# A change to a kernel

A Trainium2 kernel in raw Bass. Each change is traced through the code before it is run; then its result is given, and at the end why.

## The inputs

From the reference program:

~~~python
kernel_name = 'mk_xattn_ffn_d2_seqx_r4_1ad2f1'
~~~

The reference program's inputs, by name, type and shape:

~~~text
x: float32 [32, 256, 256]
ctx_768: float32 [32, 77, 192]
L0_xattn_Wq: float32 [256, 1024]
L0_xattn_Wk: float32 [192, 1024]
L0_xattn_Wv: float32 [192, 1024]
L0_xattn_Wo: float32 [1024, 256]
L0_xattn_bo: float32 [256]
L0_ffn_w_gate: int32 [768, 256]
L0_ffn_w_up: int32 [768, 256]
L0_ffn_w_down: int32 [256, 768]
L1_xattn_Wq: float32 [256, 1024]
L1_xattn_Wk: float32 [192, 1024]
L1_xattn_Wv: float32 [192, 1024]
L1_xattn_Wo: float32 [1024, 256]
L1_xattn_bo: float32 [256]
L1_ffn_rhs: float32 [256, 256]
~~~

## The kernel

This version passes the check below. Parts that the changes do not touch are left out, as marked.

~~~python
from contextlib import ExitStack
import numpy as np
import concourse.bass as bass
from concourse import mybir
ALU = mybir.AluOpType
ACT = mybir.ActivationFunctionType
F32 = mybir.dt.float32
F32R = mybir.dt.float32r
F16 = mybir.dt.float16
I32 = mybir.dt.int32
AX_X = mybir.AxisListType.X
P = 128
HEADS, DH = 16, 64
UNITS = 4
HPU = HEADS // UNITS
PPU = HPU // 2
EPS = 1e-5
INT8_MAX = 127.0
MAGIC = 1.5 * 2.0 ** 23
def xattn_ffn_kernel(nc, x, ctx, wq0, wk0, wv0, wo0, bo0, w_gate, w_up, w_down,
                     wq1, wk1, wv1, wo1, bo1, rhs, out):
    B, NQ, D = x.shape
    NK, DC = ctx.shape[1], ctx.shape[2]
    INNER = HEADS * DH
    HID = w_gate.shape[0]
    QT = NQ // P
    KT = D // P
    MT = INNER // P
# ... lines 29 to 38 left out
    W_UP = 64.0
    Q_DOWN, O_DOWN = DH ** -0.5 / W_UP, 1.0 / W_UP
# ... lines 41 to 44 left out
    with stack:
        def sb(name, shape, dt, where=stack):
            return where.enter_context(nc.sbuf_tensor(name, shape, dt))
        def sem(name):
            return stack.enter_context(nc.semaphore(name))
# ... lines 50 to 60 left out
        wo_h = [sb(f"wo_h{l}", [P, MT, D], F16) for l in range(2)]
        wo_l = [sb(f"wo_l{l}", [P, MT, D], F16) for l in range(2)]
# ... lines 63 to 69 left out
        x_in, xn = (x_pair[:, i, :].rearrange("p (t d) -> p t d", d=D) for i in range(2))
        st1 = sb("st1", [P, QT, 6], F32)
        mv1 = sb("mv1", [P, QT, 2], F32)
        ve1 = sb("ve1", [P, QT], F32)
        rs1 = sb("rs1", [P, QT], F32)
        psum = stack.enter_context(nc.psum_tensor("psum", [P, 8, 512], F32))
# ... lines 76 to 109 left out
        s_x = sem("s_x")
        s_st, s_mv, s_ve, s_rs, s_xn = (sem(f"s_{a}") for a in ("st", "mv", "ve", "rs", "xn"))
# ... lines 112 to 186 left out
        with nc.Block() as block:
            @block.sync
            def _(sp):
# ... lines 190 to 202 left out
                sp.sem_inc(s_sk, SK)
                sp.sem_inc(s_sv, SV)
# ... lines 205 to 231 left out
                sp.dma_start(x_in, x[0].rearrange("(t p) d -> p t d", p=P)).then_inc(s_x, 16)
# ... lines 233 to 237 left out
            def _(pool):
# ... lines 239 to 245 left out
                for j in range(4, 8):
# ... lines 247 to 254 left out
                    pool.tensor_tensor(lo, kv_raw[j][0:rows, :], hi[0:rows, :].bitcast(F32),
                                       ALU.subtract).then_inc(s_kp, 1)
# ... lines 257 to 285 left out
                pool.wait_ge(s_mv, QT)
                pool.tensor_tensor(ve1[:, :], mv1[:, :, 1], eps[:, :], ALU.add).then_inc(s_ve, 1)
# ... lines 288 to 341 left out
            def _(dve):
                def kv_low(j):
                    _, hi, lo, rows = kv_items[j]
                    dve.wait_ge(s_kh, j + 1)
                    dve.tensor_tensor(lo, kv_raw[j][0:rows, :], hi[0:rows, :].bitcast(F32), ALU.subtract).then_inc(s_kl, 1)
                def split_group(i, par):
                    dve.wait_ge(s_ch, 3 * i + 1)
                    dve.tensor_tensor(c0l[par][:, :], psum[:, 0, 0:GRP], c0h[par][:, :].bitcast(F32),
                                      ALU.subtract).then_inc(s_cl, 1)
                    dve.wait_ge(s_ch, 3 * i + 3)
                    dve.tensor_tensor(c1[par][DCR:P, :], psum[DCR:P, 1, 0:GRP], c1t[DCR:P, :].bitcast(F32),
                                      ALU.subtract).then_inc(s_cl, 1)
                def low_tile(i, j, l, kind, a, b):
                    rows, cols, place = kv_place(kind, a, b)
                    dve.wait_ge(s_kvh, i * KVT + j + 1)
                    dve.tensor_tensor(place(1), psum[0:rows, 2 + j % RING, 0:cols], place(0),
                                      ALU.subtract).then_inc(s_kvf, 1)
# ... lines 359 to 376 left out
                def qo_low(k):
                    _, hi, lo, scale = qo_items[k]
                    dve.wait_ge(s_wh, k + 1)
                    dve.scalar_tensor_tensor(out=lo, in0=qo_raw[k % 3], scalar=scale,
                                             in1=hi, op0=ALU.mult, op1=ALU.subtract).then_inc(s_wl, 1)
                def scales_of_rhs():
                    dve.wait_ge(s_rt, 1)
                    rt = psum[:, 0, :].rearrange("p (t d) -> p t d", d=D)
                    dve.tensor_reduce(r_amax[:, :], rt, AX_X, ALU.max, apply_absolute_value=True).then_inc(s_rq, 1)
                    dve.wait_ge(s_rq, 1)
                    dve.tensor_scalar(r_scale[:, :], r_amax[:, :], 1e-12, 1.0 / INT8_MAX, ALU.max,
                                      ALU.mult).then_inc(s_rq, 1)
                    dve.wait_ge(s_rq, 2)
                    dve.reciprocal(r_inv[:, :], r_scale[:, :]).then_inc(s_rq, 1)
# ... lines 391 to 395 left out
                def round_rhs():
                    dve.wait_ge(s_rq, 5)
                    dve.tensor_scalar(r_q2, r_q, -INT8_MAX, MAGIC, ALU.max, ALU.add).then_inc(s_rq, 1)
                    dve.wait_ge(s_rq, 6)
                    dve.tensor_scalar(r_q, r_q2, MAGIC, None, ALU.subtract).then_inc(s_rq, 1)
                def spread_scale(t):
# ... lines 402 to 405 left out
                    dve.tensor_scalar(r_sp, ident[:, :], 0.0, r_scale[:, t:t + 1], ALU.mult, ALU.add).then_inc(s_rq, 1)
# ... lines 407 to 429 left out
                dve.wait_ge(s_x, 16)
                for t in range(QT):
                    dve.bn_stats(st1[:, t, :], x_in[:, t, :]).then_inc(s_st, 1)
                dve.wait_ge(s_st, QT)
                for t in range(QT):
                    dve.bn_aggr(mv1[:, t, :], st1[:, t, :]).then_inc(s_mv, 1)
                dve.wait_ge(s_rs, 1)
                for t in range(QT):
                    dve.tensor_scalar(xn[:, t, :], x_in[:, t, :], mv1[:, t, 0:1], rs1[:, t:t + 1],
                                      ALU.subtract, ALU.mult).then_inc(s_xn, 1)
            @block.tensor
            def _(pe):
# ... lines 442 to 448 left out
                def tile_product(i, par, j, l, kind, a, b):
# ... lines 450 to 456 left out
                    h0, l0, h1 = c0h[par], c0l[par], c1[par]
# ... lines 458 to 462 left out
                    else:
                        w = slice(b * 512, (b + 1) * 512)
                        ts = slice(SUB[a][0], SUB[a][0] + rows)
                        terms = [(h0[:, ts], kf_h[2][l][:, w]), (l0[:, ts], kf_h[2][l][:, w]),
                                 (h0[:, ts], kf_l[2][l][:, w]), (h1[:, ts], kf_h[3][l][:, w]),
                                 (h1[:, ts], kf_l[3][l][:, w])]
                    for q, (lhsT, r) in enumerate(terms):
                        last = pe.matmul(o, lhsT, r, start=(q == 0), stop=(q == len(terms) - 1))
                    last.then_inc(s_kv, 1)
                pe.sem_inc(s_kvf, RING)
                pe.wait_ge(s_z, 7)
                turn_group(0)
                def group(i, par):
                    pe.wait_ge(s_cl, 2 * i + 2)
                    for j, tile in enumerate(kv_tiles()):
# ... lines 478 to 508 left out
                for j, tile in enumerate(kv_tiles()):
# ... lines 510 to 522 left out
        xT_h = sb("xT_h", [P, KT, NQ], F16)
        xT_l = sb("xT_l", [P, KT, NQ], F16)
        kb = [sb(f"kb{g}", [P, 2, HALF, 2 * NK], F16) for g in range(2)]
        vb = [sb(f"vb{g}", [NK, 2, 2 * HPU * DH], F16) for g in range(2)]
        qT_h = [sb(f"qT_h{i}", [P, PPU, NQ], F16) for i in range(2)]
        qT_l = [sb(f"qT_l{i}", [P, PPU, NQ], F16) for i in range(2)]
        nmax = [sb(f"nmax{i}", [P, QT, HPU], F32) for i in range(2)]
        ex = [sb(f"ex{i}", [P, QT, HPU, NK], F32) for i in range(2)]
        den = [sb(f"den{i}", [P, QT, HPU], F32) for i in range(2)]
        rden = [sb(f"rden{i}", [P, QT, HPU], F32) for i in range(2)]
        pr = sb("pr", [P, QT, HPU, NK], F32)
        p16 = [sb(f"p16_{i}", [P, QT, 2, HPU, P], F16) for i in range(2)]
        pT = [sb(f"pT_{i}", [P, 2 * HPU, NQ], F16) for i in range(2)]
        oT_h = sb("oT_h", [P, PPU, NQ], F16)
        oT_l = sb("oT_l", [P, PPU, NQ], F16)
        x1 = sb("x1", [P, QT, D], F32)
        st2, st3 = (sb(f"st{i}", [P, QT, 6], F32) for i in (2, 3))
        mv2, mv3 = (sb(f"mv{i}", [P, QT, 2], F32) for i in (2, 3))
        rs2, rs3 = (sb(f"rs{i}", [P, QT], F32) for i in (2, 3))
        ve2, ve3 = (sb(f"ve{i}", [P, QT], F32) for i in (2, 3))
        nm = [sb(f"nm{i}", [P, QT], F32) for i in (1, 2, 3)]
        nmr = [sb(f"nmr{i}", [P, QT], F32) for i in (1, 2, 3)]
        yn = sb("yn", [P, QT, D], F32)
        x2 = sb("x2", [P, QT, D], F32)
        x2T_h = sb("x2T_h", [P, KT, NQ], F16)
        x2T_l = sb("x2T_l", [P, KT, NQ], F16)
        th = sb("th", [P, 2, NQ], F32)
        sg = sb("sg", [P, 2, NQ], F32)
        hf = sb("hf", [P, 2, NQ], F32)
        hT_h = sb("hT_h", [P, HC, NQ], F16)
        hT_l = sb("hT_l", [P, HC, NQ], F16)
        am = sb("am", [P, QT], F32)
        lsc = sb("lsc", [P, QT], F32)
        linv = sb("linv", [P, QT], F32)
        q_a = sb("q_a", [P, QT, D], F32)
        q_i = sb("q_i", [P, QT, D], F16)
        qiT = sb("qiT", [P, KT, NQ], F16)
        ya = sb("ya", [P, QT, D], F32)
        y = sb("y", [P, QT, D], F32)
        SC = psum[:, 0:2, 0:HPU * NK]
        OV = psum[:, 4, :].rearrange("p (a q) -> p a q", q=NQ)
        OA = psum[:, 5, :].rearrange("p (t d) -> p t d", d=D)
        RG = [psum[:, i, :].rearrange("p (a q) -> p a q", q=NQ) for i in (6, 7, 2, 3)]
        s_late = sem("s_late")
        s_lh, s_ll = sem("s_lh"), sem("s_ll")
        s_kb = [sem(f"s_kb{g}") for g in range(2)]
        s_vb = [sem(f"s_vb{g}") for g in range(2)]
        s_xr = sem("s_xr")
        s_y = sem("s_y")
        s_xt, s_xh, s_xl = sem("s_xt"), sem("s_xh"), sem("s_xl")
        s_q, s_qh, s_ql = sem("s_q"), sem("s_qh"), sem("s_ql")
# ... lines 574 to 580 stand in the diff
        s_oa = sem("s_oa")
        s_xb, s_x1 = sem("s_xb"), sem("s_x1")
        s_st2, s_mv2, s_x2 = (sem(f"s_{a}") for a in ("st2", "mv2", "x2"))
        s_st3, s_mv3, s_yn = (sem(f"s_{a}") for a in ("st3", "mv3", "yn"))
        s_stgo = [sem(f"s_stgo{i}") for i in range(3)]
        s_var = [sem(f"s_var{i}") for i in range(3)]
        s_inv = [sem(f"s_inv{i}") for i in range(3)]
        s_nmr = [sem(f"s_nmr{i}") for i in range(3)]
        s_ys, s_nl, s_ngo = sem("s_ys"), sem("s_nl"), sem("s_ngo")
        s_xt2, s_x2h, s_x2l = sem("s_xt2"), sem("s_x2h"), sem("s_x2l")
        s_g, s_th, s_sg, s_hf, s_hh, s_hl = (sem(f"s_{a}") for a in ("g", "th", "sg", "hf", "hh", "hl"))
        s_d, s_yd = sem("s_d"), sem("s_yd")
        s_am, s_ls, s_li, s_qa, s_qi = (sem(f"s_{a}") for a in ("am", "ls", "li", "qa", "qi"))
        s_yx, s_yq = sem("s_yx"), sem("s_yq")
# ... lines 595 to 600 left out
        def as_f16(bank):
            return bank[:, 0, :].bitcast(F16).rearrange("p (k q) -> p k q", q=NQ)
        def batch_of(ap, b):
            return ap[bass.ds(b, 1)].rearrange("o p t d -> (o p) t d")
        def layer_of(g):
            return None if g < 0 or g >= NB else g // B
        def uses(l3, l2, l1, l0, ln, lnn):
            out = []
            for u in range(UNITS):
                if l0 is not None and (u < 2 or ln is not None):
                    out.append(("q", u))
                if l2 == 0:
                    out += [[("gu", 1), ("gu", 2)], [("gu", 3)], [("gu", 5)], []][u]
                if u == 1:
                    if l2 == 1:
                        out.append(("turned_q", 0))
                    if l0 is not None and ln is not None:
                        out.append(("turned_x", 0))
                    if l2 == 0:
                        out.append(("gu", 4))
                    if l2 == 1:
                        out += [("down", 0), ("down", 1)]
                if u == 3:
                    if l1 == 0:
                        out.append(("turned_x2", 0))
                    if l2 == 0:
                        out += [("down", 0), ("down", 1)]
                    if l1 == 0:
                        out.append(("gu", 0))
            return out
        def released(use, h, l2):
            kind, k = use
            if kind == "q":
                return s_ql, UNITS * h + k + 3
            if kind == "turned_x":
                return s_xl, h + 2
            if kind == "turned_x2":
                return s_x2l, h
            if kind == "turned_q":
                return s_qe, h - 1 - B
            if kind == "gu":
                return s_hf, HC * (h - 1 if k == 0 else h - 2) + k + 1
            if l2 == 0:
                return s_yd, QT * (h - 2) + k + 1
            return s_ya, QT * (h - 2 - B) + k + 1
        kinds, gu0, place = {}, None, 1
        last_use = [(("q", 2), -1), (("q", 3), -1), (("turned_x", 0), -1), None]
        for h in range(NB + 2):
            ls = tuple(layer_of(h + d) for d in (-3, -2, -1, 0, 1, 2))
            plan = {}
# ... lines 651 to 664 left out
        def bodies(eng, body):
            def one(h, like):
                ls, plan, gu0 = kinds[like]
# ... lines 668 to 677 left out
        with nc.Block() as block:
            @block.sync
            def _(sp):
                def load_keys(g, at, l):
                    for a in range(2):
                        sp.dma_start(kb[g][a * DH:(a + 1) * DH, :, :, a * NK:(a + 1) * NK].rearrange(
                            "p r m k -> p (r m) k"),
                            keys_d[l][a * DH:(a + 1) * DH, g, :, bass.ds(at, NK)]).then_inc(s_kb[g], 16)
# ... lines 686 to 689 left out
                def turn_probabilities(n, i, t, p_free):
                    if p_free is not None:
                        sp.wait_ge(s_pv, p_free)
                        sp.sem_inc(s_pgo, 1)
                    sp.wait_ge(s_pl, QT * n + t + 1)
                    sp.sem_inc(s_pgo, 1)
                    sp.dma_start_transpose(pT[i][:, :, t * P:(t + 1) * P],
                                           p16[i][:, t, :, :, :].rearrange("p r h k -> p (r h k)")).then_inc(s_pt[i], 16)
# ... lines 698 to 707 left out
                sp.sem_inc(s_y, 16)
                sp.sem_inc(s_ys, 16)
# ... lines 710 to 713 left out
                def body(h, plan, like, gu0, l3, l2, l1, l0, ln, lnn):
# ... lines 715 to 726 left out
                    for u in range(UNITS):
# ... lines 728 to 731 left out
                        if l0 is not None and u == 0:
                            if l1 is not None:
                                sp.wait_ge(s_s, QT * n)
# ... lines 735 to 737 left out
                            load_values(0, at_own, l0)
                        if l3 == 0 and u == 0:
                            sp.wait_ge(s_yd, QT * (h - 2))
                            sp.dma_start(batch_of(y_dst[0], b_mid), y[:, :, :]).then_inc(s_y, 16)
                        if l3 == 0 and u == 1:
                            sp.wait_ge(s_yn, QT * (h - 2))
                            sp.dma_start(batch_of(n_dst, b_mid), yn[:, :, :]).then_inc(s_ys, 16)
                        if lnn == 0 and u == 1:
                            sp.wait_ge(s_xn, QT * (h + 2))
                            load_x(x_in[:, :, :], s_x, b_far, 0)
                        if l0 is not None and u == 2:
                            if ln is not None:
                                sp.wait_ge(s_s, QT * (n + 2))
                                load_keys(0, at_next, ln)
                            if l1 is not None:
                                sp.wait_ge(s_pv, n)
                            load_values(1, at_own, l0)
                        if lnn == 1 and u == 2:
                            sp.wait_ge(s_ys, 16 * (h + 4 - B))
                            sp.sem_inc(s_ngo, 1)
                            sp.wait_ge(s_xt, h + 2)
                            sp.dma_start(xn, batch_of(n_dst, b_far)).then_inc(s_nl, 16)
                        if u == 3 and l0 is not None:
                            if l0 == 1:
                                sp.wait_ge(s_y, 16 * (h + 2 - B))
                            if l1 is not None:
                                sp.wait_ge(s_x1, h)
                            load_x(x_res[:, :, :], s_xr, b_own, l0)
                        if like == 0 and u == 3:
                            load_late()
                        if u == 3 and l2 == 1:
                            sp.wait_ge(s_yq, h - 1 - B)
                            sp.dma_start(batch_of(y_dst[1], b_out), y[:, :, :]).then_inc(s_y, 16)
                bodies(sp, body)
                sp.wait_ge(s_y, 16 * (NB + 1))
            @block.tensor
            def _(pe):
# ... lines 775 to 780 left out
                def scores(n, u, k_need):
# ... lines 782 to 784 left out
                    for t in range(QT):
                        if not (isinstance(n, int) and n == 0):
                            pe.wait_ge(s_e, QT * (n - 1) + t + 1)
                        for a in range(PPU):
                            o = SC[:, t, a * 2 * NK:(a + 1) * 2 * NK]
                            ts = slice(t * P, (t + 1) * P)
                            for q, (w, part) in enumerate(((qT_h[i], 0), (qT_h[i], 1), (qT_l[i], 0))):
                                last = pe.matmul(o, w[:, a, ts], kb[u // 2][:, part, u % 2 * PPU + a, :], start=(q == 0),
                                                 stop=(q == 2))
                        last.then_inc(s_s, 1)
                def queries(u, l, o):
                    for a in range(PPU):
                        w = slice((u * PPU + a) * P, (u * PPU + a + 1) * P)
                        terms = [(ww, xx, k) for k in range(KT) for ww, xx in
                                 ((wq_h[l], xT_h), (wq_h[l], xT_l), (wq_l[l], xT_h))]
                        for q, (ww, xx, k) in enumerate(terms):
                            last = pe.matmul(o[:, a, :], ww[:, k, w], xx[:, k, :], start=(q == 0),
                                             stop=(q == len(terms) - 1))
                    last.then_inc(s_q, 1)
                def project(n, u, l):
                    pe.wait_ge(s_ol, n + 1)
                    for t in range(QT):
                        for a in range(PPU):
                            ts, k = slice(t * P, (t + 1) * P), u * PPU + a
                            for q, (oo, ww) in enumerate(((oT_h, wo_h[l]), (oT_l, wo_h[l]), (oT_h, wo_l[l]))):
                                first = u == 0 and t == 0 and a == 0 and q == 0
                                last = pe.matmul(OA[:, t, :], oo[:, a, ts], ww[:, k, :], start=first,
                                                 stop=(u == UNITS - 1 and a == PPU - 1 and q == 2),
                                                 skip_group_check=True)
                    if u == UNITS - 1:
                        last.then_inc(s_oa, 1)
                def weigh_values(n, u, v_need, p_need):
                    pe.wait_ge(s_vb[u // 2], v_need)
                    if not (isinstance(n, int) and n == 0):
                        pe.wait_ge(s_ol, n)
                    pe.wait_ge(s_pt[u % 2], p_need)
                    for a in range(PPU):
                        for q, (part, pp) in enumerate(((0, 0), (0, 1), (1, 0))):
                            for b in range(2):
                                hd = 2 * a + b
                                c = (u % 2 * HPU + hd) * DH
                                last = pe.matmul(OV[b * DH:(b + 1) * DH, a, :], vb[u // 2][:, part, c:c + DH],
                                                 pT[u % 2][0:NK, pp * HPU + hd, :], start=(q == 0), stop=(q == 2))
                    last.then_inc(s_pv, 1)
                def gate_up(c, o):
                    for a, w in ((0, wgT), (1, wuT)):
                        terms = [(k, xx) for k in range(KT) for xx in (x2T_h, x2T_l)]
                        for q, (k, xx) in enumerate(terms):
# ... lines 833 to 835 left out
                def down(t, o):
                    terms = [(c, hh) for c in range(HC) for hh in (hT_h, hT_l)]
                    for q, (c, hh) in enumerate(terms):
# ... lines 839 to 847 left out
                turn(RG[2], xn).then_inc(s_xt, 1)
                pe.wait_ge(s_xl, 1)
                queries(0, 0, RG[0])
                queries(1, 0, RG[1])
                def body(h, plan, like, gu0, l3, l2, l1, l0, ln, lnn):
                    n = UNITS * h
                    def bank(*use):
                        where, before = plan[use]
                        if before is not None:
                            d = before[1]
                            l2_then = kinds[like + d][0][1] if like + d >= 0 else None
                            pe.wait_ge(*released(before[0], h + d, l2_then))
                        return RG[where]
                    if like == B - 1:
                        pe.wait_ge(s_ll, len(late_items))
                    for u in range(UNITS):
                        two, three = (l0 if u >= d else l1 for d in (2, 3))
                        if l0 is not None:
                            scores(n + u, u, 32 * (h + 1))
                        if ("q", u) in plan:
                            if u == 2:
                                pe.wait_ge(s_xl, h + 2)
                            queries((u + 2) % UNITS, l0 if u < 2 else ln, bank("q", u))
                        if l2 == 1 and u == 1:
                            pe.wait_ge(s_qi, h - 1 - B)
# ... lines 873 to 882 stand in the diff
                            pe.wait_ge(*((s_xn, QT * (h + 2)) if ln == 0 else (s_nl, 16 * (h + 2 - B))))
                            turn(bank("turned_x", 0), xn).then_inc(s_xt, 1)
                        if two is not None:
                            weigh_values(n + u - 2, (u - 2) % UNITS, 16 * (h if u < 2 else h + 1),
# ... lines 887 to 892 stand in the diff
                                quantised(t, bank("down", t))
                        if l1 == 0 and u == 3:
                            pe.wait_ge(s_x2, QT * h)
                            turn(bank("turned_x2", 0), x2).then_inc(s_xt2, 1)
                        if l2 == 0 and u == 3:
                            pe.wait_ge(s_hl, HC * (h - 1))
                            for t in range(QT):
                                down(t, bank("down", t))
                        if l1 == 0 and u == 3:
                            pe.wait_ge(s_x2l, h)
                            gate_up(0, bank("gu", 0))
                bodies(pe, body)
            @block.scalar
            def _(act):
                def high(dst, src, scale=1.0):
                    return act.activation(dst, src, ACT.Copy, scale=scale)
                act.wait_ge(s_xt, 1)
                high(xT_h[:, :, :], RG[2]).then_inc(s_xh, 1)
                for i in range(2):
                    act.wait_ge(s_q, i + 1)
                    high(qT_h[i][:, :, :], RG[i], Q_DOWN).then_inc(s_qh, 1)
                def body(h, plan, like, gu0, l3, l2, l1, l0, ln, lnn):
                    n = UNITS * h
                    def bank(*use):
                        return RG[plan[use][0]]
                    def tanh_gate(c, b):
                        act.wait_ge(s_g, HC * b + c + 1)
                        act.activation(th[:, c % 2, :], bank("gu", c)[:, 0, :], ACT.Tanh,
                                       scale=G_SCALE).then_inc(s_th, 1)
                    def high_hidden(c):
                        act.wait_ge(s_hf, HC * (h - 2) + c + 1)
                        high(hT_h[:, c, :], hf[:, c % 2, :]).then_inc(s_hh, 1)
                    def exponentials(i, t):
                        for b in range(HPU):
                            last = act.activation(ex[i][:, t, b, :], SC[:, t, b * NK:(b + 1) * NK], ACT.Exp,
                                                  bias=nmax[i][:, t, b:b + 1], accum_out=den[i][:, t, b:b + 1])
                        last.then_inc(s_e, 1)
                    def normalise(dst, src, rs, nmr, s_done):
                        for t in range(QT):
                            act.activation(dst[:, t, :], src[:, t, :], ACT.Identity, scale=rs[:, t:t + 1],
# ... lines 933 to 988 stand in the diff
                            act.wait_ge(s_late, 16 * len(late_items))
                            act.activation(hi, late_raw[:, u, :], ACT.Copy, scale=scale).then_inc(s_lh, 1)
                bodies(act, body)
            @block.vector
            def _(dve):
                def low(dst, src, hi):
                    return dve.tensor_tensor(dst, src, hi, ALU.subtract)
                def low_q(i, src):
                    return dve.scalar_tensor_tensor(out=qT_l[i][:, :, :], in0=src, scalar=Q_DOWN, in1=qT_h[i][:, :, :],
                                                    op0=ALU.mult, op1=ALU.subtract)
                def statistics(src, st, mv, s_st_, s_go, s_mv_, g):
                    for t in range(QT):
                        dve.bn_stats(st[:, t, :], src[:, t, :]).then_inc(s_st_, 1)
                    dve.wait_ge(s_st_, QT * (g + 1))
                    dve.sem_inc(s_go, 1)
                    for t in range(QT):
                        dve.bn_aggr(mv[:, t, :], st[:, t, :]).then_inc(s_mv_, 1)
                dve.wait_ge(s_xh, 1)
                low(xT_l[:, :, :], RG[2], xT_h[:, :, :]).then_inc(s_xl, 1)
                dve.wait_ge(s_qh, 1)
                low_q(0, RG[0]).then_inc(s_ql, 1)
                dve.wait_ge(s_x, 32)
                statistics(x_in, st1, mv1, s_st, s_stgo[0], s_mv, 1)
                def body(h, plan, like, gu0, l3, l2, l1, l0, ln, lnn):
                    n = UNITS * h
                    def bank(*use):
                        return RG[plan[use][0]]
                    def hidden(c):
                        k = HC * (h - 2) + c
                        o = RG[gu0] if c == 0 else bank("gu", c)
                        dve.wait_ge(s_th, k + 1)
                        dve.scalar_tensor_tensor(out=sg[:, c % 2, :], in0=th[:, c % 2, :], scalar=1.0,
                                                 in1=o[:, 0, :], op0=ALU.add, op1=ALU.mult).then_inc(s_sg, 1)
# ... lines 1022 to 1024 left out
                        dve.scalar_tensor_tensor(out=hf[:, c % 2, :], in0=o[:, 1, :], scalar=HID_SCALE,
                                                 in1=sg[:, c % 2, :], op0=ALU.mult, op1=ALU.mult).then_inc(s_hf, 1)
                    def out_rows(t):
                        dve.wait_ge(s_d, QT * (h - 2) + t + 1)
                        dve.wait_ge(s_yx, h - 1)
                        dve.scalar_tensor_tensor(out=y[:, t, :], in0=bank("down", t)[:, 0, :], scalar=FFN_SCALE,
                                                 in1=y[:, t, :], op0=ALU.mult, op1=ALU.add).then_inc(s_yd, 1)
                    def descale(t):
                        dve.wait_ge(s_a1, QT * (h - 2 - B) + t + 1)
                        dve.scalar_tensor_tensor(out=ya[:, t, :], in0=bank("down", t)[:, 0, :],
                                                 scalar=lsc[:, t:t + 1], in1=rhs_sb[:, :], op0=ALU.mult,
                                                 op1=ALU.mult).then_inc(s_ya, 1)
# ... lines 1037 to 1074 stand in the diff
                            if like != 1:
                                dve.wait_ge(s_x2, QT * (h - 1))
                            if l2 == 0:
                                dve.wait_ge(s_yx, h - 1)
                            elif l2 == 1:
# ... lines 1080 to 1116 stand in the diff
                            dve.wait_ge(s_yd, QT * (h - 1))
                            statistics(y, st3, mv3, s_st3, s_stgo[2], s_mv3, h - 2)
                        if like == 2:
                            _, hi, lo, scale = late_items[u]
                            dve.wait_ge(s_lh, u + 1)
                            dve.scalar_tensor_tensor(out=lo, in0=late_raw[:, u, :], scalar=scale,
                                                     in1=hi, op0=ALU.mult,
                                                     op1=ALU.subtract).then_inc(s_ll, 1)
                bodies(dve, body)
            @block.gpsimd
            def _(pool):
                for t in kb:
                    pool.memset(t[:, :, :, :], 0.0).then_inc(s_kz, 1)
                for t in p16:
                    pool.memset(t[:, :, :, :, :], 0.0).then_inc(s_kz, 1)
                def inverse(k, mv, ve, rs, s_mv_, mv_need, g):
                    pool.wait_ge(s_mv_, mv_need)
                    pool.tensor_tensor(ve[:, :], mv[:, :, 1], eps[:, :], ALU.add).then_inc(s_var[k], 1)
                    pool.tensor_tensor(nm[k][:, :], mv[:, :, 0], minus[:, :], ALU.mult).then_inc(s_var[k], 1)
                    pool.wait_ge(s_var[k], 2 * (g + 1))
                    pool.tensor_tensor(rs[:, :], ve[:, :], half_neg[:, :], ALU.pow).then_inc(s_inv[k], 1)
                    pool.wait_ge(s_inv[k], g + 1)
                    pool.tensor_tensor(nmr[k][:, :], nm[k][:, :], rs[:, :], ALU.mult).then_inc(s_nmr[k], 1)
                def body(h, plan, like, gu0, l3, l2, l1, l0, ln, lnn):
                    n = UNITS * h
                    def low_hidden(c):
                        pool.wait_ge(s_hh, HC * (h - 2) + c + 1)
# ... lines 1144 to 1156 stand in the diff
                    def add_bias():
                        pool.wait_ge(s_xr, 16 * h)
                        bias = bo_b[l1][:, :].unsqueeze(1).to_broadcast([P, QT, D])
                        pool.tensor_tensor(x_res[:, :, :], x_res[:, :, :], bias, ALU.add).then_inc(s_xb, 1)
# ... lines 1161 to 1166 stand in the diff
                            inverse(1, mv2, ve2, rs2, s_mv2, QT * h, h - 1)
                        if l2 == 1 and u == 2:
                            pool.wait_ge(s_y, 16 * (h - 1))
                            pool.wait_ge(s_ya, QT * (h - 1 - B))
# ... lines 1171 to 1194 stand in the diff
        'L1_xattn_Wo', 'L1_xattn_bo', 'L1_ffn_rhs']
_OUTS = [((32, 256, 256), 'float32')]
def kernel(**inputs):
    import numpy as _np
    import concourse.bacc as _bacc
    from concourse import mybir as _mybir
    from concourse.bass_utils import run_bass_kernel_spmd as _run
    nc = _bacc.Bacc("TRN2", target_bir_lowering=False, num_devices=1)
    arrays, args = {}, []
    for name in _INS:
# ... lines 1205 to 1207 left out
    for i, (shape, dtype) in enumerate(_OUTS):
# ... lines 1209 to 1213 left out
~~~

## The check

Each version is built for the chip and then run in the instruction-level simulator with its race detector on. The run must end, and the outputs must be finite and agree with the reference within bounds. A version can fail by a data race, a semaphore race, a deadlock, NaN or inf, wrong values, a read of memory that it has not written, or a refusal by the build. The simulator fills memory that was never written with NaN and refuses most reads of bytes that still belong to an earlier tile. The race detector takes semaphore waits and drains, with what follows from them, as order. Queue order serves between TensorE's matmuls and transposes, except in the row-tile case below; on another engine it does not order a compute instruction's write after an earlier compute instruction's read, whatever the distance. It also counts as data races, when nothing orders them, two engines on one PSUM bank and 32-partition quadrant, reads included; two matmuls from different row tiles of one tiling mode into one bank and quadrant; and two Pool instructions in which different Q7 cores both read or both write the same 16 partitions, the cores being counted from each operand's start partition. A wait on an engine's compute instruction covers its earlier compute instructions. Most reads of SBUF or PSUM bytes last written under another tensor's name are refused, padding included.

## Change 1, to the kernel above

~~~diff
--- before.py
+++ after.py
@@ -574,7 +574,7 @@
         s_s, s_m = sem("s_s"), sem("s_m")
         s_e = sem("s_e")
         s_r, s_p = sem("s_r"), sem("s_p")
-        s_ph, s_pl = sem("s_ph"), sem("s_pl")
+        s_ph, s_pl, s_prgo = sem("s_ph"), sem("s_pl"), sem("s_prgo")
         s_pgo = sem("s_pgo")
         s_pt = [sem(f"s_pt{i}") for i in range(2)]
         s_pv, s_oh, s_ol = sem("s_pv"), sem("s_oh"), sem("s_ol")
@@ -873,10 +873,6 @@
                             turn(as_f16(bank("turned_q", 0)), q_i).then_inc(s_qt, 1)
                         if l2 == 0 and u == 2:
                             gate_up(5, bank("gu", 5))
-                        if three is not None:
-                            if u == 3 and l1 is not None:
-                                pe.wait_ge(s_x1, h)
-                            project(n + u - 3, (u - 3) % UNITS, three)
                         if l2 == 0 and u < 2:
                             gate_up((1, 3)[u], bank("gu", (1, 3)[u]))
                         if ("turned_x", 0) in plan and u == 1:
@@ -887,6 +883,10 @@
                                          32 * (2 * h + (u - 2) // 2 + 1))
                         if l2 == 0 and u < 2:
                             gate_up((2, 4)[u], bank("gu", (2, 4)[u]))
+                        if three is not None:
+                            if u == 3 and l1 is not None:
+                                pe.wait_ge(s_x1, h)
+                            project(n + u - 3, (u - 3) % UNITS, three)
                         if l2 == 1 and u == 1:
                             pe.wait_ge(s_qe, h - 1 - B)
                             for t in range(QT):
@@ -933,56 +933,56 @@
                                            bias=nmr[:, t:t + 1]).then_inc(s_done, 1)
                     for u in range(UNITS):
                         two = l0 if u >= 2 else l1
+                        if l2 == 1 and u == 0:
+                            act.wait_ge(s_nmr[1], h - 1)
+                            if like == B + 2:
+                                act.wait_ge(s_xt2, B)
+                            normalise(x2, x1, rs2, nmr[1], s_x2)
+                        if l3 == 0 and u == 1:
+                            act.wait_ge(s_nmr[2], h - 2)
+                            act.wait_ge(s_ys, 16 * (h - 2))
+                            normalise(yn, y, rs3, nmr[2], s_yn)
                         if l0 is not None:
                             if l1 is not None or u >= 2:
                                 act.wait_ge(s_p, QT * (n + u - 1))
-                            act.wait_ge(s_m, QT * (n + u) + 1)
+                            act.wait_ge(s_m, n + u + 1)
                             exponentials(u % 2, 0)
                         if l2 == 0:
                             high_hidden((0, 2, 4, 5)[u])
                         if l2 == 0 and u == 2:
                             tanh_gate(5, h - 2)
+                        if ("turned_x", 0) in plan and u == 1:
+                            act.wait_ge(s_xt, h + 2)
+                            high(xT_h[:, :, :], bank("turned_x", 0)).then_inc(s_xh, 1)
                         if l0 is not None:
-                            act.wait_ge(s_m, QT * (n + u) + 2)
                             exponentials(u % 2, 1)
                         if l2 == 0 and u < 2:
                             tanh_gate((1, 3)[u], h - 2)
-                        if l1 is not None and u == 3:
-                            act.wait_ge(s_nmr[1], h)
-                            if l1 == 0 and like != 1:
-                                act.wait_ge(s_xt2, h - 1)
-                            if like == B + 1:
-                                act.wait_ge(s_xt2, B)
-                            normalise(x2, x1, rs2, nmr[1], s_x2)
-                        if ("q", u) in plan:
-                            act.wait_ge(s_q, n + u + 3)
-                            high(qT_h[u % 2][:, :, :], bank("q", u), Q_DOWN).then_inc(s_qh, 1)
                         if l2 == 1 and u == 0:
                             act.wait_ge(s_li, h - 1 - B)
                             for t in range(QT):
                                 act.activation(q_a[:, t, :], x2[:, t, :], ACT.Copy, scale=linv[:, t:t + 1],
                                                bias=MAGIC).then_inc(s_qa, 1)
-                        if ("turned_x", 0) in plan and u == 1:
-                            act.wait_ge(s_xt, h + 2)
-                            high(xT_h[:, :, :], bank("turned_x", 0)).then_inc(s_xh, 1)
                         if two is not None:
                             act.wait_ge(s_pv, n + u - 1)
                             high(oT_h[:, :, :], OV).then_inc(s_oh, 1)
+                        if ("q", u) in plan:
+                            act.wait_ge(s_q, n + u + 3)
+                            high(qT_h[u % 2][:, :, :], bank("q", u), Q_DOWN).then_inc(s_qh, 1)
                         if l2 == 0 and u < 2:
                             high_hidden((1, 3)[u])
                             tanh_gate((2, 4)[u], h - 2)
-                        if l3 == 0 and u == 0:
-                            act.wait_ge(s_nmr[2], h - 2)
-                            act.wait_ge(s_ys, 16 * (h - 2))
-                            normalise(yn, y, rs3, nmr[2], s_yn)
                         if ln == 0 and u == 0:
                             act.wait_ge(s_nmr[0], h + 1)
                             act.wait_ge(s_xt, h + 1)
                             normalise(xn, x_in, rs1, nmr[0], s_xn)
                         if l1 == 0 and u == 3:
+                            act.wait_ge(s_nmr[1], h)
+                            if like != 1:
+                                act.wait_ge(s_xt2, h - 1)
+                            normalise(x2, x1, rs2, nmr[1], s_x2)
                             act.wait_ge(s_xt2, h)
                             high(x2T_h[:, :, :], bank("turned_x2", 0)).then_inc(s_x2h, 1)
-                        if l1 == 0 and u == 3:
                             tanh_gate(0, h - 1)
                         if like == 1:
                             _, hi, lo, scale = late_items[u]
@@ -1037,38 +1037,53 @@
                     def reciprocals(u, t):
                         dve.wait_ge(s_e, QT * (n + u) + t + 1)
                         dve.reciprocal(rden[u % 2][:, t, :], den[u % 2][:, t, :]).then_inc(s_r, 1)
-                    def high_probabilities(u, t):
-                        i = u % 2
-                        if t == 0 and (l1 is not None or u >= 2):
-                            dve.wait_ge(s_pt[i], 32 * (2 * h + (u - 2) // 2 + 1))
-                        dve.wait_ge(s_p, QT * (n + u) + t + 1)
-                        dve.tensor_copy(p16[i][:, t, 0, :, 0:NK], pr[:, t, :, :]).then_inc(s_ph, 1)
                     for u in range(UNITS):
                         three = l0 if u >= 3 else l1
-                        if l0 is not None:
-                            for t in range(QT):
-                                dve.wait_ge(s_s, QT * (n + u) + t + 1)
-                                dve.tensor_reduce(nmax[u % 2][:, t, :], SC[:, t, :].rearrange("p (h k) -> p h k", k=NK),
-                                                  AX_X, ALU.max, negate=True).then_inc(s_m, 1)
                         if three is not None:
                             dve.wait_ge(s_oh, n + u - 2)
                             low(oT_l[:, :, :], OV, oT_h[:, :, :]).then_inc(s_ol, 1)
+                        if l0 is not None:
+                            dve.wait_ge(s_s, QT * (n + u + 1))
+                            dve.tensor_reduce(nmax[u % 2][:, :, :], SC.rearrange("p t (h k) -> p t h k", k=NK), AX_X,
+                                              ALU.max, negate=True).then_inc(s_m, 1)
                         if l2 == 0:
                             hidden((0, 2, 4, 5)[u])
+                        if l2 == 1 and u == 0:
+                            g = h - 2 - B
+                            dve.wait_ge(s_x2, QT * (h - 1))
+                            dve.tensor_reduce(am[:, :], x2[:, :, :], AX_X, ALU.max,
+                                              apply_absolute_value=True).then_inc(s_am, 1)
+                            dve.wait_ge(s_am, g + 1)
+                            dve.tensor_scalar(lsc[:, :], am[:, :], 1e-12, 1.0 / INT8_MAX, ALU.max,
+                                              ALU.mult).then_inc(s_ls, 1)
+                            dve.wait_ge(s_ls, g + 1)
+                            dve.reciprocal(linv[:, :], lsc[:, :]).then_inc(s_li, 1)
+                        if l2 == 1 and u == 2:
+                            for t in range(QT):
+                                descale(t)
+                        if l1 is not None and u == 3:
+                            dve.wait_ge(s_x1, h)
+                            statistics(x1, st2, mv2, s_st2, s_stgo[1], s_mv2, h - 1)
                         if l0 is not None and (u < 3 or ln is not None):
                             dve.wait_ge(s_qh, n + u + 2)
                             low_q((u + 1) % 2, RG[(u + 1) % 2]).then_inc(s_ql, 1)
-                        if l0 is not None:
-                            reciprocals(u, 0)
                         if l2 == 1 and u == 1:
                             dve.wait_ge(s_qt, h - 1 - B)
                             dve.tensor_scalar(qiT[:, :, :], as_f16(bank("turned_q", 0)), -INT8_MAX, None,
                                               ALU.max).then_inc(s_qe, 1)
+                        if l0 is not None:
+                            reciprocals(u, 0)
+                        if ("turned_x", 0) in plan and u == 1:
+                            dve.wait_ge(s_xh, h + 2)
+                            low(xT_l[:, :, :], bank("turned_x", 0), xT_h[:, :, :]).then_inc(s_xl, 1)
+                        if l0 is not None:
+                            reciprocals(u, 1)
                         if l2 == 0 and u < 2:
                             hidden((1, 3)[u])
-                        if l0 is not None:
-                            reciprocals(u, 1)
-                            high_probabilities(u, 0)
+                        if l2 == 1 and u == 0:
+                            dve.wait_ge(s_qa, QT * (h - 1 - B))
+                            dve.tensor_scalar(q_i[:, :, :], q_a[:, :, :], MAGIC + INT8_MAX, MAGIC,
+                                              ALU.min, ALU.subtract).then_inc(s_qi, 1)
                         if l1 is not None and u == 2:
                             dve.wait_ge(s_oa, h)
                             dve.wait_ge(s_xb, h)
@@ -1080,37 +1095,12 @@
                                 dve.wait_ge(s_yq, h - 1 - B)
                             dve.scalar_tensor_tensor(out=x1[:, :, :], in0=OA, scalar=O_DOWN, in1=x_res[:, :, :],
                                                      op0=ALU.mult, op1=ALU.add).then_inc(s_x1, 1)
-                        if l0 is not None:
-                            high_probabilities(u, 1)
-                        if l1 is not None and u == 2:
-                            dve.wait_ge(s_x1, h)
-                            statistics(x1, st2, mv2, s_st2, s_stgo[1], s_mv2, h - 1)
-                        if l2 == 1 and u == 0:
-                            dve.wait_ge(s_qa, QT * (h - 1 - B))
-                            dve.tensor_scalar(q_i[:, :, :], q_a[:, :, :], MAGIC + INT8_MAX, MAGIC,
-                                              ALU.min, ALU.subtract).then_inc(s_qi, 1)
-                        if ("turned_x", 0) in plan and u == 1:
-                            dve.wait_ge(s_xh, h + 2)
-                            low(xT_l[:, :, :], bank("turned_x", 0), xT_h[:, :, :]).then_inc(s_xl, 1)
-                        if l2 == 1 and u == 1:
-                            for t in range(QT):
-                                descale(t)
-                        if l1 == 1 and u == 3:
-                            g = h - 1 - B
-                            dve.wait_ge(s_x2, QT * h)
-                            dve.tensor_reduce(am[:, :], x2[:, :, :], AX_X, ALU.max,
-                                              apply_absolute_value=True).then_inc(s_am, 1)
-                            dve.wait_ge(s_am, g + 1)
-                            dve.tensor_scalar(lsc[:, :], am[:, :], 1e-12, 1.0 / INT8_MAX, ALU.max,
-                                              ALU.mult).then_inc(s_ls, 1)
-                            dve.wait_ge(s_ls, g + 1)
-                            dve.reciprocal(linv[:, :], lsc[:, :]).then_inc(s_li, 1)
+                        if lnn == 0 and u == 3:
+                            dve.wait_ge(s_x, 16 * (h + 3))
+                            statistics(x_in, st1, mv1, s_st, s_stgo[0], s_mv, h + 2)
                         if l1 == 0 and u == 3:
                             dve.wait_ge(s_x2h, h)
                             low(x2T_l[:, :, :], bank("turned_x2", 0), x2T_h[:, :, :]).then_inc(s_x2l, 1)
-                        if lnn == 0 and u == 3:
-                            dve.wait_ge(s_x, 16 * (h + 3))
-                            statistics(x_in, st1, mv1, s_st, s_stgo[0], s_mv, h + 2)
                         if l2 == 0 and u == 3:
                             for t in range(QT):
                                 out_rows(t)
@@ -1144,13 +1134,17 @@
                         pool.tensor_tensor(hT_l[:, c, :], hf[:, c % 2, :], hT_h[:, c, :],
                                            ALU.subtract).then_inc(s_hl, 1)
                     def probabilities(u, t):
+                        d = p16[u % 2]
+                        if t == 0 and (l1 is not None or u >= 2):
+                            pool.wait_ge(s_pt[u % 2], 32 * (2 * h + (u - 2) // 2 + 1))
                         if l1 is not None or u > 0:
                             pool.wait_ge(s_pl, QT * (n + u - 1) + t + 1)
                         pool.wait_ge(s_r, QT * (n + u) + t + 1)
                         r = rden[u % 2][:, t, :].unsqueeze(2).to_broadcast([P, HPU, NK])
                         pool.tensor_tensor(pr[:, t, :, :], ex[u % 2][:, t, :, :], r, ALU.mult).then_inc(s_p, 1)
-                    def low_probabilities(u, t):
-                        d = p16[u % 2]
+                        pool.wait_ge(s_p, QT * (n + u) + t + 1)
+                        pool.sem_inc(s_prgo, 1)
+                        pool.tensor_copy(d[:, t, 0, :, 0:NK], pr[:, t, :, :]).then_inc(s_ph, 1)
                         pool.wait_ge(s_ph, QT * (n + u) + t + 1)
                         pool.tensor_tensor(d[:, t, 1, :, 0:NK], pr[:, t, :, :], d[:, t, 0, :, 0:NK],
                                            ALU.subtract).then_inc(s_pl, 1)
@@ -1161,6 +1155,20 @@
                     for u in range(UNITS):
                         if ln == 0 and u == 0:
                             inverse(0, mv1, ve1, rs1, s_mv, QT * (h + 2), h)
+                        if l1 is not None and u == 1:
+                            add_bias()
+                        if l2 == 0:
+                            if u == 2:
+                                pool.wait_ge(s_y, 16 * (h - 1))
+                                if l3 == 0:
+                                    pool.wait_ge(s_yn, QT * (h - 2))
+                            low_hidden((0, 2, 4, 5)[u])
+                            if u == 2:
+                                pool.tensor_copy(y[:, :, :], x1[:, :, :]).then_inc(s_yx, 1)
+                        if l0 is not None:
+                            probabilities(u, 0)
+                        if l2 == 0 and u < 2:
+                            low_hidden((1, 3)[u])
                         if l3 == 0 and u == 0:
                             inverse(2, mv3, ve3, rs3, s_mv3, QT * (h - 2), h - 3)
                         if l1 is not None and u == 3:
@@ -1171,24 +1179,8 @@
                             if l3 == 0:
                                 pool.wait_ge(s_yn, QT * B)
                             pool.tensor_tensor(y[:, :, :], ya[:, :, :], x1[:, :, :], ALU.add).then_inc(s_yq, 1)
-                        if l1 is not None and u == (1 if l2 == 1 else 2):
-                            add_bias()
-                        if l2 == 0:
-                            low_hidden((0, 2, 4, 5)[u])
-                        if l0 is not None:
-                            probabilities(u, 0)
-                        if l2 == 0 and u == 1:
-                            pool.wait_ge(s_y, 16 * (h - 1))
-                            if l3 == 0:
-                                pool.wait_ge(s_yn, QT * (h - 2))
-                        if l2 == 0 and u < 2:
-                            low_hidden((1, 3)[u])
-                        if l2 == 0 and u == 1:
-                            pool.tensor_copy(y[:, :, :], x1[:, :, :]).then_inc(s_yx, 1)
                         if l0 is not None:
                             probabilities(u, 1)
-                            for t in range(QT):
-                                low_probabilities(u, t)
                 bodies(pool, body)
 _INS = ['x', 'ctx_768', 'L0_xattn_Wq', 'L0_xattn_Wk', 'L0_xattn_Wv', 'L0_xattn_Wo', 'L0_xattn_bo',
         'L0_ffn_w_gate', 'L0_ffn_w_up', 'L0_ffn_w_down', 'L1_xattn_Wq', 'L1_xattn_Wk', 'L1_xattn_Wv',
~~~

### Trace

1. Hunks in order.
- Semaphores: adds `s_prgo`.
- PE: `project(n + u - 3, ...)` with its `s_x1` wait moves from before `weigh_values(n + u - 2, ...)` and the (2, 4) `gate_up` to after them. It touches `oT_h`, `oT_l`, OA (bank 5), OV (bank 4), `s_ol`, `s_pv`.
- ACT: x2 normalise for layer 1 moves to the next h, u 0; yn moves to u 1; `s_m` now counts one per unit; `turned_x` copy moves between the two exponentials; `high(oT_h)` comes before the q copy.
- DVE: `low(oT_l)` moves first; one maximum over banks 0 and 1; `high_probabilities` is removed; statistics of x1, `am`/`lsc`/`linv`, `descale`, `q_i`, `xT_l` move.
- x_in statistics now come before `x2T_l`.
- Pool: `probabilities` gains the `s_pt` wait, the high copy, the `s_prgo` increment and the low part; `add_bias`, the y copy and its waits move.

2. `s_prgo`: only `pool.sem_inc(s_prgo, 1)` touches it and no printed wait reads it. No wait can be met wrongly through it.

3. Does the merged maximum fit? `SC.rearrange("p t (h k) -> p t h k", k=NK)` gives [P, 2, 4, NK], and the output `nmax[u % 2][:, :, :]` is [P, 2, 4]. It reads two banks of PSUM with one input on VectorE, which is allowed.
   Unit 0: `dve.wait_ge(s_s, 2)`, one increment, ACT waits `s_m` 1. Unit 5 (h=1, u=1): `s_s` 12, `s_m` 6. ACT needs no second wait, because the one instruction covers both t. PE writes SC of the next unit at t only after `s_e` of this unit, which follows `s_m`. Banks 0 and 1 are in order.
   `nmax` of unit m-2 was read before `s_e` of m-2. PE waited on later `s_e` values before giving `s_s` for m, so its rewriting is ordered.

4. Pool high copy. `tensor_copy(d[:, t, 0, :, 0:NK], pr[:, t, :, :])` is SBUF to SBUF, legal on Pool. It reads `pr` after `pool.wait_ge(s_p, QT * (n + u) + t + 1)`, a real wait on its own engine. The old readers of p16 outside Pool are the transposes: at unit 2 the wait is `s_pt[0]` 32, which is units of that parity up to unit 0, two transposes of 16 each. At unit 5 (h=1, u=1) it is `s_pt[1]` 32*(2-1+1)=64, units 1 and 3. Right.
   The memset of p16 is an earlier Pool instruction, covered by the `s_p` wait. `pr` is rewritten after `s_pl` of the unit before, and low waits `s_ph`, so both readers are done.
   With the DVE's waits on `s_p` gone, is `rden` still safe? `reciprocals` waits on `s_e` of the unit, and ACT waited `s_p` QT*(n+u-1) before it, covering the Pool read of unit m-2. It is ordered.

5. The move of `project`. Iteration u of PE now runs `weigh_values(n+u-2)`, whose last matmul does `then_inc(s_pv, 1)`, and then `project(n+u-3)`, which waits `s_ol` n+u-2 and reads `oT_h[:, a, ts]` and `oT_l`. Both are single buffers: `oT_h = sb("oT_h", [P, PPU, NQ], F16)`.
   Who rewrites `oT_h`? ACT in the same iteration: `act.wait_ge(s_pv, n + u - 1)`, then `high(oT_h[:, :, :], OV)`. Does that wait cover the projection that reads the old content?
   By hand, h=0, u=2: `weigh_values(0)` gives `s_pv` 1, and ACT writes `oT_h` for unit 0, `s_oh` 1. `three` is l1 = None, so there is no projection.
   h=0, u=3: DVE waits `s_oh` 1, writes `oT_l`, `s_ol` 1. PE `weigh_values(1)` waits `s_ol` 1 and gives `s_pv` 2. Only then does `project(0)` start its 12 matmuls reading `oT_h` and `oT_l`. ACT waits `s_pv` 2 and writes `oT_h` for unit 1. The increment precedes the projection in PE order, so it says nothing of those reads.

6. Does any other ACT wait close it? Before this write in h=0, u=3, ACT waits `s_p` 4, `s_m` 4 and `s_pv` 2. `s_m` 4 follows `s_s` 8, from `scores(3)`, issued at the head of iteration 3 and so before `project(0)`. `s_q` of u=3 now comes after the oT copy, and its queries are before `project` anyway. The projection itself increments nothing except `s_oa`, at unit 3. In the old order `project` stood before `weigh_values`, and `s_pv` did cover it.
   From the other side, does PE order its reads before ACT's write? It does not: `project(0)` waits only for `s_ol` 1, already met. Thus the read and the write are unordered on every schedule.

7. `oT_l` in the following iteration: DVE waits `s_oh` n+u-2, which rests on `s_pv` again, and now does `low(oT_l)` first, before its `s_s` wait. At h=1, u=0 `s_oh` is 2 and `project(0)` is still not covered. The same gap exists there.
   A middle trip, h=5, u=1: `weigh_values(19)` gives `s_pv` 20, ACT waits 20 and writes `oT_h`, `project(18)` follows on PE. The last trip is alike.

8. Can a hang be met before h=0, u=3? ACT u=1 waits `s_xt` 2 between its exponentials. PE's turn needs `s_xn` 4, from ACT u=0, and comes after `scores(1)`, which needs `s_e` of unit 0. DVE's `xT_l` needs `s_xh` 2, given before exponentials t=1. Pool at h=0 waits `s_r` and its own semaphores; `reciprocals(u, 0)` comes after `low_q`, whose `s_qh` was given in the previous ACT iteration. No cycle appears. Some bank plans are left out and are not judged.

9. Later moves, briefly. x2 for layer 1 at u=0 of h waits `s_nmr[1]` h-1, and DVE waits `s_x2` QT*(h-1) before `am`. The x1 overwrite at u=2 keeps its `s_x2` QT*(h-1) wait. The y copy at u=2 keeps the `s_y` wait before it. None is met before step 5.

10. Weighing: the first and certain fault is ACT's write of `oT_h` against the PE reads in `project`, already at h=0, u=3, with `oT_l` next. Values may be spoiled too, but the detector should report the unordered pair first. The forecast is a data race.

Verdict before the run: it fails with a data race (chance of passing: 4 in 100).

### Result

The version failed with a data race.

~~~text
RaceCondition: Single-core race (core 0)
WRITE(oT_h) without proper synchronization with prior op READ(oT_h) which is PE instruction #1223, but this WRITE is only synchronized with PE instructions through #1220.
Prior Instruction I-2887 :  PE Matmult out=[dt.float32@psum_set+2560:[[4096, 128], [1, 256]]] in=[dt.float16@wo_l0_set:[[2048, 128], [1, 256]], dt.float16@oT_h_set:[[512, 128], [1, 128]]] start_tensor_calc=False stop_tensor_calc=False tile_size=(128, 128) tile_position=(0, 0) 
Current Instruction I-6383 : ACT Activation wait:S[s_pv]>=2 out=[dt.float16@oT_h_set:[[512, 128], [1, 512]]] in=[dt.float32@psum_set+2048:[[4096, 128], [1, 512]], 0, 1, 0] func=ActivationFunctionType.Copy  update:S[s_oh]++1
~~~

## Why change 1 failed

Another version passed the same check. Against the failing version:

~~~diff
--- before.py
+++ after.py
@@ -533,8 +533,8 @@
         pr = sb("pr", [P, QT, HPU, NK], F32)
         p16 = [sb(f"p16_{i}", [P, QT, 2, HPU, P], F16) for i in range(2)]
         pT = [sb(f"pT_{i}", [P, 2 * HPU, NQ], F16) for i in range(2)]
-        oT_h = sb("oT_h", [P, PPU, NQ], F16)
-        oT_l = sb("oT_l", [P, PPU, NQ], F16)
+        oT_h = [sb(f"oT_h{i}", [P, PPU, NQ], F16) for i in range(2)]
+        oT_l = [sb(f"oT_l{i}", [P, PPU, NQ], F16) for i in range(2)]
         x1 = sb("x1", [P, QT, D], F32)
         st2, st3 = (sb(f"st{i}", [P, QT, 6], F32) for i in (2, 3))
         mv2, mv3 = (sb(f"mv{i}", [P, QT, 2], F32) for i in (2, 3))
@@ -806,7 +806,7 @@
                     for t in range(QT):
                         for a in range(PPU):
                             ts, k = slice(t * P, (t + 1) * P), u * PPU + a
-                            for q, (oo, ww) in enumerate(((oT_h, wo_h[l]), (oT_l, wo_h[l]), (oT_h, wo_l[l]))):
+                            for q, (oo, ww) in enumerate(((oT_h[u % 2], wo_h[l]), (oT_l[u % 2], wo_h[l]), (oT_h[u % 2], wo_l[l]))):
                                 first = u == 0 and t == 0 and a == 0 and q == 0
                                 last = pe.matmul(OA[:, t, :], oo[:, a, ts], ww[:, k, :], start=first,
                                                  stop=(u == UNITS - 1 and a == PPU - 1 and q == 2),
@@ -965,7 +965,7 @@
                                                bias=MAGIC).then_inc(s_qa, 1)
                         if two is not None:
                             act.wait_ge(s_pv, n + u - 1)
-                            high(oT_h[:, :, :], OV).then_inc(s_oh, 1)
+                            high(oT_h[u % 2][:, :, :], OV).then_inc(s_oh, 1)
                         if ("q", u) in plan:
                             act.wait_ge(s_q, n + u + 3)
                             high(qT_h[u % 2][:, :, :], bank("q", u), Q_DOWN).then_inc(s_qh, 1)
@@ -1041,7 +1041,7 @@
                         three = l0 if u >= 3 else l1
                         if three is not None:
                             dve.wait_ge(s_oh, n + u - 2)
-                            low(oT_l[:, :, :], OV, oT_h[:, :, :]).then_inc(s_ol, 1)
+                            low(oT_l[(u + 1) % 2][:, :, :], OV, oT_h[(u + 1) % 2][:, :, :]).then_inc(s_ol, 1)
                         if l0 is not None:
                             dve.wait_ge(s_s, QT * (n + u + 1))
                             dve.tensor_reduce(nmax[u % 2][:, :, :], SC.rearrange("p t (h k) -> p t h k", k=NK), AX_X,
~~~

The change moves `project(n + u - 3, ...)` behind `weigh_values(n + u - 2, ...)`, whose last matmul carries `then_inc(s_pv, 1)`. At h=0, u=3 the second `s_pv` increment comes from `weigh_values` of unit 1, and `project` of unit 0 reads the single buffer `oT_h` only after it in PE order. ACT waits `s_pv` >= 2 and overwrites `oT_h`. That wait covers PE through #1220, while the read is #1223, I-2887, a later matmul of `project` against `wo_l0`. In the passing kernel `project` stood before `weigh_values`, so the same wait covered its reads.

The repair makes `oT_h` and `oT_l` pairs, with `project` reading index `u % 2`. Unit 1 then goes to the other slot. Slot 0 is next written for unit 2 after `s_pv` >= 3, from `weigh_values` issued after `project` of unit 0. `oT_l` is likewise covered through `s_oh`. The race is cured, not silenced.

The detector's rule, from the message, is that a semaphore covers PE instructions only up to the one that increments it. By the Trainium skill's architecture overview, engines run in parallel and synchronise only through semaphores, so on a chip the copy can overwrite operands still to be read: a real hazard (not run).

The trace in hindsight. Steps 5 and 6 decided it: `s_pv` 2 is given before `project(0)` reads `oT_h`, which is the pair, the wait value and the unit in the message. One sentence of step 8 is false: at h=0 Pool does not wait only on `s_r` and its own semaphores, since `inverse` also waits `s_mv` 4 at u=0 and `probabilities` waits `s_pt[0]` 32 at u=2. The forecast does not rest on it. The second fault, `oT_l` in step 7, is not named by the message; the passing version removes it by the same doubling. Step 8's doubt about a hang before h=0, u=3 rested partly on left-out bank plans; the passing version keeps that order, which settles it in the simulator. Step 9 checked the later moves only briefly; they too stand unchanged in the version that passed.

To carry over. When a reader of a single buffer is moved past the instruction whose increment the buffer's next writer waits for, recount whether that wait still covers the reader; if not, give the buffer a second slot or another wait, or move the reader back before that instruction.
